# A change to a kernel

A Trainium2 kernel in raw Bass. Each change is traced through the code before it is run; then its result is given, and at the end why.

## The inputs

From the reference program:

~~~python
kernel_name = 'mk_sandwich_d1_jaxref_r4_70ec3f'
~~~

The reference program's inputs, by name, type and shape:

~~~text
L0_attn_x: float32 [4, 1024, 512]
L0_attn_qkv_w: float32 [16, 48]
L0_attn_conv_w0: float32 [8, 1, 3, 3]
L0_attn_conv_b0: float32 [8]
L0_attn_conv_w1: float32 [8, 1, 3, 3]
L0_attn_conv_b1: float32 [8]
L0_attn_proj_w: float32 [16, 16]
L0_attn_proj_b: float32 [16]
L0_attn_ln_w: float32 [16]
L0_attn_ln_b: float32 [16]
L0_ffn_w_gate: int8 [512, 2048]
L0_ffn_w_up: int8 [512, 2048]
L0_ffn_w_down: int8 [2048, 512]
L0_ffn_s_gate: float32 [2048]
L0_ffn_s_up: float32 [2048]
L0_ffn_s_down: float32 [512]
~~~

## The kernel

This version passes the check below. Parts that the changes do not touch are left out, as marked.

~~~python
from contextlib import ExitStack
import concourse.bass as bass
from concourse import mybir
P = 128
B, H, W = 4, 1024, 512
C = 16
HB = C // 2
WIN = 8
INTER = 2048
EPS = 1e-5
ROWS = 512
TILES = B * H // ROWS
NCH = ROWS // (4 * WIN)
EDGE = W // 2
SLICES = 2
NQ = ROWS // P
KB = W // P
MB = INTER // P
QKVL = 4 * P
XSCALE = 2.0 ** 10
SOFTMAX_SCALE = HB ** -0.5
F32 = mybir.dt.float32
F16 = mybir.dt.float16
I8 = mybir.dt.int8
I32 = mybir.dt.int32
ALU = mybir.AluOpType
ACT = mybir.ActivationFunctionType
AX = mybir.AxisListType
UNITS = 4
FIRST_CONSTS = 3
LATER = 9
CASTS = 3 * KB
SETUP_POOL = 4
LAG = 3
SPLITS = 4
ATT_LINKS = 20
def sandwich_kernel(nc, x, qkv_w, conv_w0, conv_b0, conv_w1, conv_b1, proj_w, proj_b, ln_w, ln_b,
                    w_gate, w_up, w_down, s_gate, s_up, s_down, scratch, out):
    with ExitStack() as ctx:
        def sb(name, shape, dt=F32):
            return ctx.enter_context(nc.sbuf_tensor(name, shape, dt))
        def pb(name, shape=(P, 512), dt=F32):
            return ctx.enter_context(nc.psum_tensor(name, list(shape), dt))
        def sem(name):
            return ctx.enter_context(nc.semaphore(name))
        wg = sb("wg", [P, KB, INTER], F16)
        wu = sb("wu", [P, KB, INTER], F16)
        wd = sb("wd", [P, MB, W], F16)
        wqkvl = sb("wqkvl", [P, 4, WIN, C])
        wprev = sb("wprev", [P, WIN, HB])
        wnext = sb("wnext", [P, WIN, HB])
        wproj = sb("wproj", [P, P])
        ident = sb("ident", [P, P])
        pair = sb("pair", [P, P])
        bproj = sb("bproj", [P, C])
        lnw = sb("lnw", [P, C])
        lnb = sb("lnb", [P, C])
        neghalf = sb("neghalf", [P, WIN])
        eps1 = sb("eps1", [P, WIN])
        epsx = sb("epsx", [P, NQ])
        epsc = sb("epsc", [P, 1])
        sgate = sb("sgate", [P, MB])
        sup = sb("sup", [P, MB])
        sdown = sb("sdown", [P, W])
        cbc = sb("cbc", [C, 1])
        pbias = sb("pbias", [P, C])
        msum = sb("msum", [P, 2])
        sprod = sb("sprod", [P, MB])
        top = sb("top", [P, 8])
        ones = sb("ones", [1, P])
        tokens = sb("tokens", [P, WIN + 2])
        xb = sb("xb", [P, WIN, EDGE])
        bst = sb("bst", [P, WIN, 6])
        mv = sb("mv", [P, WIN, 2])
        dmean = sb("dmean", [P, WIN])
        ln1 = sb("ln1", [P, 4, WIN])
        xt = sb("xt", [P, WIN, P])
        qkvl = sb("qkvl", [P, SLICES, WIN, QKVL])
        xl = sb("xl", [P, SLICES, WIN, P])
        prod = sb("prod", [P, 2, 4 * WIN * WIN * HB])
        sum4 = sb("sum4", [P, 2, 1024])
        probs = sb("probs", [P, 2, WIN, WIN, WIN])
        smax = sb("smax", [P, 2, WIN * WIN])
        ssum = sb("ssum", [P, 2 * WIN * WIN])
        attn = sb("attn", [P, 2, WIN, WIN, HB])
        catt = sb("catt", [P, 2, 4, P])
        cent = sb("cent", [P, WIN, WIN, C])
        csq = catt[:].rearrange("p u h (t c) -> p (u h) t c", c=C)
        cvar = sb("cvar", [P, WIN * WIN])
        crs = sb("crs", [P, WIN * WIN])
        ratt = sb("ratt", [P, WIN, C, C])
        early = ratt[:].rearrange("p h c t -> p (h c t)")
        wsm = early[0:C, 0:3 * C]
        wvt = early[0:C, 3 * C:6 * C].rearrange("p (f c) -> p f c", f=3)
        filt = early[0:C, P:P + 2 * HB * 9].rearrange("p (b n) -> p b n", b=2)
        pws = early[0:C, 3 * P:3 * P + C]
        cbr = early[0:C, 4 * P:5 * P]
        spread = early[0:C, 5 * P:6 * P]
        tapped = early[:, 6 * P:7 * P].rearrange("p (s t c) -> p s t c", s=2, t=WIN)
        o1 = sb("o1", [P, NQ, W])
        xr = sb("xr", [P, NQ, W])
        x1 = sb("x1", [P, NQ, W])
        fst = sb("fst", [P, NQ, 6])
        fmv = sb("fmv", [P, 3, NQ, 2])
        frs = sb("frs", [P, 3, 2, NQ])
        yst = sb("yst", [P, NQ, 6])
        xhi = sb("xhi", [P, KB, ROWS], F16)
        xlo = sb("xlo", [P, KB, ROWS], F16)
        gact = sb("gact", [P, 2, ROWS])
        fuse = sb("fuse", [P, 2, ROWS])
        fhi = sb("fhi", [P, SPLITS, ROWS], F16)
        flo = sb("flo", [P, SPLITS, ROWS], F16)
        y = o1
        ps_gate = pb("ps_gate")
        ps_up = pb("ps_up")
        ps_acc = [pb(f"ps_acc{q}") for q in range(NQ)]
        ps_t = pb("ps_t")
        ps_q = pb("ps_q")
        s_const = sem("s_const")
        s_const2 = sem("s_const2")
        s_wload = [sem("s_wload_g"), sem("s_wload_u"), sem("s_wload_d")]
        rows_spread = sem("rows_spread")
        tokens_done = sem("tokens_done")
        blocks_done = sem("blocks_done")
        wvt_done = sem("wvt_done")
        pws_done = sem("pws_done")
        cb_done = sem("cb_done")
        setup_dve = sem("setup_dve")
        bias_done = sem("bias_done")
        top_part = sem("top_part")
        top_row = sem("top_row")
        top_pow2 = sem("top_pow2")
        top_all = sem("top_all")
        scales_set = sem("scales_set")
        lnw_done = sem("lnw_done")
        pool_zero = sem("pool_zero")
        setup_pool = sem("setup_pool")
        w_cast = sem("w_cast")
        t_read = sem("t_read")
        q_read = sem("q_read")
        s_xb = sem("s_xb")
        ln1_chain = sem("ln1_chain")
        ln1_stats = sem("ln1_stats")
        ln1_pair = sem("ln1_pair")
        ln1_var = sem("ln1_var")
        ln1_pool = sem("ln1_pool")
        ln1_rs = sem("ln1_rs")
        xn_done = sem("xn_done")
        xt_tr = sem("xt_tr")
        qkv_done = sem("qkv_done")
        xl_done = sem("xl_done")
        att_chain = sem("att_chain")
        prod_done = sem("prod_done")
        half_done = sem("half_done")
        sub_done = sem("sub_done")
        exp_done = sem("exp_done")
        cat_done = sem("cat_done")
        cat_tr = sem("cat_tr")
        proj_done = sem("proj_done")
        sq_done = sem("sq_done")
        cvar_done = sem("cvar_done")
        crs_chain = sem("crs_chain")
        lnw_chain = sem("lnw_chain")
        crs_done = sem("crs_done")
        cn_done = sem("cn_done")
        ratt_done = sem("ratt_done")
        s_ratt = sem("s_ratt")
        s_o1 = sem("s_o1")
        s_xr = sem("s_xr")
        f_chain = sem("f_chain")
        f_stats = sem("f_stats")
        f_pool = sem("f_pool")
        f_rs = sem("f_rs")
        xr_sum = sem("xr_sum")
        fx_done = sem("fx_done")
        fx_tr = sem("fx_tr")
        xhi_done = sem("xhi_done")
        gate_done = sem("gate_done")
        up_done = sem("up_done")
        silu_done = sem("silu_done")
        fuse_done = sem("fuse_done")
        fhi_done = sem("fhi_done")
        flo_done = sem("flo_done")
        down_done = sem("down_done")
        y_chain = sem("y_chain")
        acc_read = sem("acc_read")
        y_stats = sem("y_stats")
        y_pool = sem("y_pool")
        y_rs = sem("y_rs")
        y_norm = sem("y_norm")
        y_sum = sem("y_sum")
        x1_done = sem("x1_done")
        s_out = sem("s_out")
        x_att = x.rearrange("b (s k h a) (e w) -> (b s) h k (a e) w", s=2, k=NCH, h=WIN, a=4, e=2)
        x_ffn = x.rearrange("b (hi lo s k g) n -> b s hi lo k (g n)", hi=2, lo=HB, s=2, g=2)
        out_ffn = out.rearrange("b (hi lo s k g) n -> b s hi lo k (g n)", hi=2, lo=HB, s=2, g=2)
        r_store = scratch.rearrange("t h (c k) (p w) -> t (k p) (h c) w", c=C, w=C)
        r_load = scratch.rearrange("t h (hi r) n -> t hi r h n", hi=2)
        def bank(i):
            return ps_q if i % 2 == 0 else ps_t
        def bank_read(i):
            return q_read if i % 2 == 0 else t_read
        def need(eng, s, value):
            if not (isinstance(value, int) and value <= 0):
                eng.wait_ge(s, value)
        def uses_of(step):
            if step[0] in ("xt_transpose", "cat_transpose"):
                return 1, 0
            if step[0] == "ln1_fin":
                return 0, 1
            if step[0] in ("qkv", "proj", "fx_transpose"):
                return (0, 1) if step[2] % 2 == 0 else (1, 0)
            return 0, 0
        def uses(steps):
            return [sum(uses_of(s)[i] for s in steps) for i in (0, 1)]
        def attention_steps(ahead):
            p, a, b, c = (1, 0), (1, 1), (2, 0), (2, 1)
            plan = [
                (1, ("qk", a, 0)), (3, ("cat_transpose", p, 0)), (4, ("cat_transpose", p, 1)), (5, ("ln1_stats", 2)),
                (6, ("proj", p, 0)), (6, ("proj", p, 1)), (7, ("qk", a, 1)), (8, ("ln1_fin", 2)),
                (9, ("square", p, 0)), (9, ("square", p, 1)), (10, ("qk", a, 2)), (10, ("ln1_apply", 2, 0)),
                (11, ("cent_var", p)), (11, ("ln1_apply", 2, 1)), (12, ("cent_std", p)), (12, ("qk", a, 3)),
                (13, ("softmax", a, 0)), (14, ("xt_transpose", b, 0)), (14, ("softmax", a, 1)), (14, ("exp", a, 0)),
                (15, ("xt_transpose", b, 1)), (15, ("cent_out", p)),
                (15, ("exp", a, 1)), (16, ("qkv", b, 0)), (16, ("pv", a, 0)), (17, ("qkv", b, 1)),
                (17, ("qkv", b, 2)), (18, ("pv", a, 1)), (18, ("qkv", b, 3)), (19, ("qkv", b, 4)), (20, ("pv", a, 2)),
                (20, ("qkv", b, 5)), (21, ("pv", a, 3)), (21, ("qkv", b, 6)), (22, ("qkv", b, 7)),
                (23, ("pv_sum", a, 2)), (23, ("pv_sum", a, 3)), (23, ("attn_out", a)), (24, ("load_xr", 1)),
                (25, ("qk", b, 0)), (26, ("cat_transpose", a, 0)), (26, ("cat_transpose", a, 1)), (26, ("qk", b, 1)),
                (27, ("qk", b, 2)), (28, ("proj", a, 0)), (27, ("token_bias", b)), (28, ("proj", a, 1)),
                (29, ("square", a, 0)), (29, ("square", a, 1)), (29, ("cent_var", a)), (29, ("xt_transpose", c, 0)),
                (30, ("cent_std", a)), (30, ("xt_transpose", c, 1)), (30, ("qk", b, 3)), (30, ("softmax", b, 0)),
                (31, ("cent_out", a)), (31, ("att_store", 1)), (32, ("qkv", c, 0)), (32, ("exp", b, 0)),
                (33, ("softmax", b, 1)), (33, ("qkv", c, 1)), (34, ("qkv", c, 2)), (35, ("exp", b, 1)),
                (35, ("pv", b, 0)), (35, ("qkv", c, 3)), (36, ("pv", b, 1)), (36, ("qkv", c, 4)),
                (37, ("qkv", c, 5)), (38, ("pv", b, 2)), (38, ("qkv", c, 6)), (39, ("qkv", c, 7)),
                (40, ("ffn_norm1", 1)), (41, ("norm1_add", 1)), (42, ("ffn_norm2", 1)), (42, ("token_bias", c)),
                (42, ("load_xb", 3)), (44, ("pv", b, 3)), (45, ("norm2_apply", 1))]
            if not ahead:
                plan = [(slot + 2 if slot >= 40 else slot, s) for slot, s in plan]
            return [(slot, s) for slot, s in plan if ahead or s[1] not in (2, 3, b, c)]
        def body_steps(first_half=True, ahead=True, before=True):
            plan = attention_steps(ahead) if first_half else []
            if not before:
                p = (1, 0)
                plan = [(0, ("pv", p, 2)), (1, ("pv", p, 3)), (2, ("pv_sum", p, 2)), (3, ("pv_sum", p, 3)),
                        (3, ("attn_out", p))] \
                    + [(max(slot, 5), step) for slot, step in plan]
            else:
                plan = [(0, ("attn_out", (1, 0)))] * first_half \
                    + [(2, ("finish", -1)), (8, ("finish_apply", -1)), (15, ("finish_add", -1, 0)),
                       (17, ("finish_add", -1, 1))] + plan
            plan.append((20, ("keep_x1", 0)))
            steps = []
            for m in range(MB):
                for i, part in enumerate(("gate", "up", "down")):
                    if part != "down":
                        steps.append((part, 0, m))
                    elif m >= LAG:
                        steps.append((part, 0, m - LAG))
                    if part == "down":
                        steps.append(("fuse", 0, m))
                    steps += [s for slot, s in plan if slot == 3 * m + i]
                    if m >= 1 and part != "down":
                        steps.append(("fuse_hi" if part == "gate" else "fuse_lo", 0, m - 1))
            fx = [("fx_transpose", 1, k) for k in range(KB)] if first_half else [None] * KB
            sums = [("pv_sum", (2, 0), u) for u in (2, 3)] if first_half and ahead else [None] * 2
            steps += [fx[0], ("down", 0, MB - 3), ("fuse_hi", 0, MB - 1), ("fuse_lo", 0, MB - 1), sums[0], fx[1],
                      ("down", 0, MB - 2), sums[1], fx[2], fx[3], ("down", 0, MB - 1)]
            return [s for s in steps if s]
        START = [("load_xb", 0), ("ln1_stats", 0), ("blocks", 0), ("ln1_fin", 0), ("scales", 0), ("ln1_apply", 0, 0), ("ln1_apply", 0, 1)] \
            + [("xt_transpose", (0, 0), u) for u in range(2)] \
            + [("qkv", (0, 0), h) for h in range(4)] + [("qk", (0, 0), 0)] \
            + [("qkv", (0, 0), h) for h in range(4, 8)] + [("token_bias", (0, 0))] \
            + [("qk", (0, 0), 1), ("qk", (0, 0), 2), ("qk", (0, 0), 3)] \
            + [("xt_transpose", (0, 1), u) for u in range(2)] + [("qkv", (0, 1), h) for h in range(2)] \
            + [("softmax", (0, 0), 0), ("exp", (0, 0), 0), ("softmax", (0, 0), 1), ("exp", (0, 0), 1)] + [("qkv", (0, 1), h) for h in range(2, 8)] \
            + [("token_bias", (0, 1)), ("load_xb", 1), ("pv", (0, 0), 0), ("cast", 0, 0), ("pv", (0, 0), 1), ("cast", 0, 1)] \
            + [("pv", (0, 0), 2), ("cast", 0, 2), ("pv", (0, 0), 3), ("pv_sum", (0, 0), 2), ("pv_sum", (0, 0), 3),
               ("attn_out", (0, 0)), ("cast", 0, 3)]
        p, a, b, c = (0, 0), (0, 1), (1, 0), (1, 1)
        BEFORE = [("qk", a, 0), ("cat_transpose", p, 0), ("cat_transpose", p, 1), ("ln1_stats", 1), ("proj", p, 0),
                  ("qk", a, 1), ("proj", p, 1), ("ln1_fin", 1), ("square", p, 0), ("square", p, 1), ("qk", a, 2),
                  ("cent_var", p), ("ln1_apply", 1, 0), ("cent_std", p), ("ln1_apply", 1, 1), ("xt_transpose", b, 0),
                  ("qk", a, 3), ("xt_transpose", b, 1), ("softmax", a, 0), ("exp", a, 0), ("cent_out", p), ("softmax", a, 1),
                  ("qkv", b, 0), ("exp", a, 1),
                  ("qkv", b, 1), ("pv", a, 0), ("qkv", b, 2), ("qkv", b, 3), ("cast", 0, 4), ("pv", a, 1),
                  ("qkv", b, 4), ("qkv", b, 5), ("cast", 0, 5), ("pv", a, 2), ("qkv", b, 6), ("qkv", b, 7),
                  ("cast", 0, 6), ("pv", a, 3), ("cast", 0, 7), ("pv_sum", a, 2), ("pv_sum", a, 3), ("attn_out", a), ("token_bias", b), ("load_xr", 0),
                  ("cast", 0, 8), ("qk", b, 0),
                  ("cat_transpose", a, 0), ("cat_transpose", a, 1), ("proj", a, 0), ("proj", a, 1), ("qk", b, 1),
                  ("square", a, 0), ("square", a, 1), ("cent_var", a), ("cent_std", a), ("qk", b, 2), ("cast", 0, 9),
                  ("cent_out", a), ("cast", 0, 10), ("cast", 0, 11), ("att_store", 0), ("xt_transpose", c, 0),
                  ("xt_transpose", c, 1), ("qk", b, 3), ("softmax", b, 0), ("exp", b, 0),
                  ("softmax", b, 1)] \
            + [("qkv", c, h) for h in range(2)] + [("exp", b, 1)] + [("qkv", c, h) for h in range(2, 8)] \
            + [("token_bias", c), ("load_xb", 2), ("pv", b, 0), ("ffn_norm1", 0), ("norm1_add", 0), ("ffn_norm2", 0),
               ("pv", b, 1), ("norm2_apply", 0)] + [("fx_transpose", 0, k) for k in range(KB)]
        FIRST = body_steps(before=False)
        MIDDLE = body_steps()
        LAST2 = body_steps(ahead=False)
        LAST1 = body_steps(first_half=False) + [("finish", 0), ("finish_apply", 0), ("finish_add", 0, 0), ("finish_add", 0, 1)]
        def walk(eng, todo):
            used = [0, 0]
            def run(steps, tile):
                for name, where, *rest in steps:
                    u = uses_of((name, where, *rest))
                    if name in todo:
                        at = tile + where if isinstance(where, int) else (tile + where[0], where[1])
                        skip = isinstance(tile, int) and name == "load_xb" and tile + where >= TILES
                        if not skip:
                            todo[name](at, *rest, used[0], used[1])
                    used[0] += u[0]
                    used[1] += u[1]
            run(START, 0)
            run(BEFORE, 0)
            run(FIRST, 0)
            n, before = uses(MIDDLE), list(used)
            with eng.Fori(1, TILES - 3) as t:
                used[:] = [before[i] + n[i] * (t - 1) for i in (0, 1)]
                run(MIDDLE, t)
            used[:] = [before[i] + n[i] * (TILES - 4) for i in (0, 1)]
            run(MIDDLE, TILES - 3)
            run(LAST2, TILES - 2)
            run(LAST1, TILES - 1)
        block = ctx.enter_context(nc.Block())
        @block.sync
        def _(sp):
            def load_xb(t, *_):
                need(sp, xt_tr, 4 * t)
                need(sp, xl_done, 4 * t)
                for h in range(WIN):
                    src = x_att[t, h] if isinstance(t, int) else x_att[bass.ds(t, 1), h].rearrange("o k p w -> (o k) p w")
                    sp.dma_start(xb[:, h, :], src).then_inc(s_xb, 16)
            def load_xr(t, *_):
                need(sp, x1_done, t)
                if isinstance(t, int) and t == 0:
                    sp.wait_ge(w_cast, 2 * KB)
                for hi in range(2):
                    if isinstance(t, int):
                        src = x_ffn[t // 2, t % 2, hi]
                    else:
                        src = x_ffn[bass.ds(t // 2, 1), bass.ds(t % 2, 1), hi].rearrange("b s lo k n -> (b s lo) k n")
                    dst = xr[:, 2 * hi:2 * hi + 2, :].rearrange("p q n -> p (q n)")
                    sp.dma_start(dst, src).then_inc(s_xr, 16)
            def att_store(t, *_):
                if isinstance(t, int) and t == 0:
                    sp.wait_ge(w_cast, CASTS)
                need(sp, s_out, 32 * (t - 1))
                need(sp, ratt_done, 2 * t + 2)
                dst = r_store[t] if isinstance(t, int) else r_store[bass.ds(t, 1)].rearrange("o p s w -> (o p) s w")
                sp.dma_start(dst, ratt[:].rearrange("p h c w -> p (h c) w")).then_inc(s_ratt, 16)
                for hi in range(2):
                    if hi == 0:
                        sp.wait_ge(s_ratt, 16 * t + 16)
                    elif isinstance(t, int) and t == 1:
                        sp.wait_ge(fx_tr, KB)
                    src = r_load[t, hi] if isinstance(t, int) else r_load[bass.ds(t, 1), hi].rearrange("o r h n -> (o r) h n")
                    dst = o1[:, 2 * hi:2 * hi + 2, :].rearrange("p g (h n) -> p (g h) n", n=P)
                    sp.dma_start(dst, src).then_inc(s_o1, 16)
            def finish_add(t, hi, *_):
                sp.wait_ge(y_sum, NQ * t + 2 * hi + 2)
                if isinstance(t, int):
                    dst = out_ffn[t // 2, t % 2, hi]
                else:
                    dst = out_ffn[bass.ds(t // 2, 1), bass.ds(t % 2, 1), hi].rearrange("b s lo k n -> (b s lo) k n")
                sp.dma_start(dst, y[:, 2 * hi:2 * hi + 2, :].rearrange("p q n -> p (q n)")).then_inc(s_out, 16)
            load_xb(0)
            sp.wait_ge(s_const2, 16 * LATER)
            for staged, w, loaded in zip((x1, xr, o1), (w_gate, w_up, w_down), s_wload):
                rows = w.shape[0] // P
                sp.dma_start(staged[:].rearrange("p q n -> p (q n)").bitcast(I32).rearrange("p (k n) -> p k n", k=rows),
                             w.rearrange("(k p) n -> p k n", p=P)).then_inc(loaded, 16)
            def load_later(t, *_):
                if not (isinstance(t, int) and t == 0):
                    load_xb(t)
            walk(sp, {"load_xb": load_later, "load_xr": load_xr, "att_store": att_store, "finish_add": finish_add})
            sp.wait_ge(s_out, 32 * TILES)
            sp.wait_ge(s_ratt, 16 * TILES)
        @block.tensor
        def _(pe):
            def ln1_fin(t, ut, uq):
                if isinstance(t, int) and t == 0:
                    pe.wait_ge(blocks_done, 1)
                pe.wait_ge(ln1_stats, t + 1)
                need(pe, q_read, uq)
                nc.tensor.matmul(ps_q[:, 0:2 * WIN], pair[:], mv[:].rearrange("p h s -> p (h s)"),
                                 start=True, stop=True).then_inc(ln1_pair, 1)
            def xt_transpose(at, u, ut, uq):
                t, g = at
                pe.wait_ge(xn_done, 2 * t + u + 1)
                need(pe, t_read, ut)
                for i in range(4):
                    mm = nc.tensor.transpose(ps_t[:, P * i:P * i + P], xb[:, 4 * u + i, P * g:P * g + P], ident[:])
                mm.then_inc(xt_tr, 1)
            def qkv(at, h, ut, uq):
                need(pe, bank_read(h), uq if h % 2 == 0 else ut)
                if h == 0:
                    pe.wait_ge(t_read, ut)
                mm = nc.tensor.matmul(bank(h)[:], xt[:, h, :], wqkvl[:].rearrange("p g t c -> p (g t c)"),
                                      start=True, stop=False, skip_group_check=True)
                down = bank(h)[:, 3 * P:4 * P].rearrange("p (t c) -> p t c", t=WIN)[:, :, HB:C]
                if h >= 1:
                    mm = nc.tensor.matmul(down, xt[:, h - 1, :], wprev[:], start=False, stop=(h == WIN - 1),
                                          skip_group_check=True)
                if h + 1 < WIN:
                    mm = nc.tensor.matmul(down, xt[:, h + 1, :], wnext[:], start=False, stop=True,
                                          skip_group_check=True)
                mm.then_inc(qkv_done, 1)
            def cat_transpose(at, u, ut, uq):
                t, g = at
                pe.wait_ge(cat_done, 2 * t + g + 1)
                need(pe, t_read, ut)
                for i in range(4):
                    mm = nc.tensor.transpose(ps_t[:, P * i:P * i + P], qkvl[:, g, 4 * u + i, 3 * P:4 * P], ident[:])
                mm.then_inc(cat_tr, 1)
            def proj(at, u, ut, uq):
                if isinstance(at[0], int) and at == (0, 0):
                    pe.wait_ge(scales_set, 1)
                pe.wait_ge(t_read, ut)
                if u == 0:
                    need(pe, q_read, uq)
                for i in range(4):
                    mm = nc.tensor.matmul(bank(u)[:, P * i:P * i + P], catt[:, u, i, :], wproj[:], start=True, stop=True)
                mm.then_inc(proj_done, 1)
            def fx_transpose(t, k, ut, uq):
                pe.wait_ge(fx_done, NQ * t + NQ)
                need(pe, bank_read(k), uq if k % 2 == 0 else ut)
                for q in range(NQ):
                    mm = nc.tensor.transpose(bank(k)[:, P * q:P * q + P], o1[:, q, P * k:P * k + P], ident[:])
                mm.then_inc(fx_tr, 1)
            def gate_or_up(ps, w, done):
                for k in range(KB):
                    for part, xs in enumerate((xhi, xlo)):
                        mm = nc.tensor.matmul(ps[:], w[:, k, :], xs[:, k, :], start=(k == 0 and part == 0),
                                              stop=(k == KB - 1 and part == 1))
                mm.then_inc(done, 1)
            def gate(t, m, ut, uq):
                if m == 0:
                    pe.wait_ge(t_read, ut)
                    pe.wait_ge(q_read, uq)
                need(pe, silu_done, MB * t + m)
                gate_or_up(ps_gate, wg[:, :, P * m:P * m + P], gate_done)
            def up(t, m, ut, uq):
                need(pe, fuse_done, MB * t + m)
                gate_or_up(ps_up, wu[:, :, P * m:P * m + P], up_done)
            def down(t, m, ut, uq):
                pe.wait_ge(flo_done, MB * t + m + 1)
                if m == 0:
                    need(pe, acc_read, NQ * t)
                for part, f in enumerate((fhi, flo)):
                    for q in range(NQ):
                        mm = nc.tensor.matmul(ps_acc[q][:], f[:, m % SPLITS, P * q:P * q + P], wd[:, m, :],
                                              start=(m == 0 and part == 0), stop=(m == MB - 1 and part == 1))
                mm.then_inc(down_done, 1)
            def blocks(t, ut, uq):
                pe.wait_ge(wvt_done, 3)
                nc.tensor.matmul(ps_acc[0][:, 0:3 * C], spread, wsm, start=True, stop=True)
                nc.tensor.matmul(ps_acc[0][:, 3 * C:6 * C], spread, wvt.rearrange("p f c -> p (f c)"),
                                 start=True, stop=True).then_inc(rows_spread, 1)
            def scales(t, ut, uq):
                pe.wait_ge(pws_done, 1)
                nc.tensor.matmul(ps_acc[1][:, 0:C], spread, pws, start=True, stop=True).then_inc(rows_spread, 1)
                pe.wait_ge(cb_done, 1)
                nc.tensor.matmul(ps_up[:, 0:C], cbr, pws, start=True, stop=True).then_inc(bias_done, 1)
                pe.wait_ge(top_part, 1)
                nc.tensor.transpose(ps_gate[0:1, 0:P], top[:, 0:1], ident[:]).then_inc(top_row, 1)
                pe.wait_ge(top_pow2, 1)
                nc.tensor.matmul(ps_acc[2][:, 0:1], ones[:], top[0:1, 2:3], start=True, stop=True).then_inc(top_all, 1)
            pe.wait_ge(setup_pool, SETUP_POOL)
            todo = {"ln1_fin": ln1_fin, "xt_transpose": xt_transpose, "qkv": qkv, "cat_transpose": cat_transpose,
                    "proj": proj, "fx_transpose": fx_transpose, "gate": gate, "up": up, "down": down,
                    "blocks": blocks, "scales": scales}
            def first_gate(t, m, ut, uq):
                if isinstance(t, int) and t == 0 and m == 0:
                    pe.wait_ge(w_cast, CASTS)
                    pe.wait_ge(scales_set, 1)
                gate(t, m, ut, uq)
# ... lines 479 to 481 left out
        def _(act):
            def ln1_apply(t, u, ut, uq):
                if u == 0:
                    act.wait_ge(ln1_rs, t + 1)
                for h in range(4 * u, 4 * u + 4):
                    a = nc.scalar.activation(xb[:, h, :], xb[:, h, :], ACT.Identity, bias=ln1[:, 3, h:h + 1],
                                             scale=ln1[:, 2, h:h + 1])
                a.then_inc(xn_done, 1)
            def xt_transpose(at, u, ut, uq):
                t, g = at
                act.wait_ge(xt_tr, 4 * t + 2 * g + u + 1)
                nc.scalar.activation(xt[:, 4 * u:4 * u + 4, :].rearrange("p h r -> p (h r)"), ps_t[:],
                                     ACT.Copy).then_inc(t_read, 1)
            def qkv(at, h, ut, uq):
                t, g = at
                act.wait_ge(qkv_done, WIN * (2 * t + g) + h + 1)
                if h == 0:
                    need(act, cat_tr, 2 * (2 * t + g) - 2)
                nc.scalar.activation(qkvl[:, g, h, :], bank(h)[:], ACT.Copy).then_inc(bank_read(h), 1)
            def exp(at, br, ut, uq):
                act.wait_ge(sub_done, 2 * (2 * at[0] + at[1]) + br + 1)
                pr = probs[:, br].rearrange("p w i j -> p (w i j)")
                nc.scalar.activation(pr, pr, ACT.Exp, scale=SOFTMAX_SCALE).then_inc(exp_done, 1)
            def cat_transpose(at, u, ut, uq):
                t, g = at
                act.wait_ge(cat_tr, 2 * (2 * t + g) + u + 1)
                need(act, cvar_done, 2 * t + g)
                nc.scalar.activation(catt[:, u].rearrange("p h r -> p (h r)"), ps_t[:], ACT.Copy).then_inc(t_read, 1)
            def square(at, u, ut, uq):
                act.wait_ge(bank_read(u), uq if u == 0 else ut)
                part = slice(4 * u, 4 * u + 4)
                nc.scalar.activation(csq[:, part].rearrange("p h t c -> p (h t c)"),
                                     cent[:, part].rearrange("p h t c -> p (h t c)"), ACT.Square).then_inc(sq_done, 1)
            def norm2_apply(t, ut, uq):
                act.wait_ge(f_rs, 2 * t + 2)
                for q in range(NQ):
                    nc.scalar.activation(o1[:, q, :], xr[:, q, :], ACT.Identity, bias=frs[:, 1, 1, q:q + 1],
                                         scale=frs[:, 1, 0, q:q + 1]).then_inc(fx_done, 1)
            def fx_transpose(t, k, ut, uq):
                act.wait_ge(fx_tr, KB * t + k + 1)
                nc.scalar.activation(xhi[:, k, :], bank(k)[:], ACT.Copy).then_inc(xhi_done, 1)
            def cent_std(at, ut, uq):
                n = 2 * at[0] + at[1]
                act.wait_ge(cvar_done, n + 1)
                need(act, cn_done, n)
                nc.scalar.activation(crs[:], cvar[:], ACT.Sqrt, bias=epsc[:]).then_inc(crs_done, 1)
            def cast(t, i, ut, uq):
                w, k = i // KB, i % KB
                if k == 0:
                    act.wait_ge(s_wload[w], 16)
                part = slice(k * INTER, k * INTER + INTER)
                staged = (x1, xr, o1)[w][:].rearrange("p q n -> p (q n)").bitcast(I8)
                dst = (wg[:].rearrange("p k n -> p (k n)"), wu[:].rearrange("p k n -> p (k n)"),
                       wd[:].rearrange("p m n -> p (m n)"))[w]
                nc.scalar.activation(dst[:, part], staged[:, part], ACT.Copy).then_inc(w_cast, 1)
            def gate(t, m, ut, uq):
                if isinstance(t, int) and t == 0 and m == 0:
                    act.wait_ge(scales_set, 1)
                act.wait_ge(gate_done, MB * t + m + 1)
                need(act, fuse_done, MB * t + m - 1)
                nc.scalar.activation(gact[:, m % 2, :], ps_gate[:], ACT.Silu,
                                     scale=sgate[:, m:m + 1]).then_inc(silu_done, 1)
            def fuse_hi(t, m, ut, uq):
                act.wait_ge(fuse_done, MB * t + m + 1)
                need(act, down_done, MB * t + m + 1 - SPLITS)
                nc.scalar.activation(fhi[:, m % SPLITS, :], fuse[:, m % 2, :], ACT.Copy).then_inc(fhi_done, 1)
            def finish_apply(t, ut, uq):
                act.wait_ge(y_rs, t + 1)
                for q in range(NQ):
                    nc.scalar.activation(y[:, q, :], y[:, q, :], ACT.Identity, bias=frs[:, 2, 1, q:q + 1],
                                         scale=frs[:, 2, 0, q:q + 1]).then_inc(y_norm, 1)
            def keep_x1(t, ut, uq):
                need(act, y_sum, NQ * t)
                if isinstance(t, int) and t == 0:
                    act.wait_ge(w_cast, CASTS)
                for q in range(NQ):
                    a = nc.scalar.activation(x1[:, q, :], xr[:, q, :], ACT.Identity, bias=frs[:, 0, 1, q:q + 1])
                a.then_inc(x1_done, 1)
# ... lines 560 to 571 left out
            for dst, src in ((sgate, s_gate), (sup, s_up)):
                act.dma_start(dst[:], src.rearrange("(m p) -> p m", p=P),
                              allow_slow_non_contiguous=True).then_inc(s_const2, 16)
            walk(act, {"ln1_apply": ln1_apply, "xt_transpose": xt_transpose, "qkv": qkv, "exp": exp,
                       "cat_transpose": cat_transpose, "square": square, "cent_std": cent_std,
                       "norm2_apply": norm2_apply, "fx_transpose": fx_transpose,
                       "gate": gate, "fuse_hi": fuse_hi, "finish_apply": finish_apply, "keep_x1": keep_x1,
                       "cast": cast})
        @block.gpsimd
        def _(pool):
            def inv_std(rs, nb, var, negmean, eps, chain, base, done, early=False):
                n = rs.shape[1]
                nc.gpsimd.tensor_tensor(rs, var, eps[:, 0:n], ALU.add).then_inc(chain, 1)
                pool.wait_ge(chain, base + 1)
                nc.gpsimd.tensor_tensor(rs, rs, neghalf[:, 0:n], ALU.pow).then_inc(chain, 1)
                pool.wait_ge(chain, base + 2)
                nc.gpsimd.tensor_tensor(nb, negmean, rs, ALU.mult).then_inc(done, 1)
            def ln1_fin(t, ut, uq):
                pool.wait_ge(ln1_var, t + 1)
                pool.wait_ge(q_read, uq + 1)
                inv_std(ln1[:, 2, :], ln1[:, 3, :], ln1[:, 0, :], ln1[:, 1, :], eps1, ln1_pool, 2 * t, ln1_rs)
            def token_bias(at, ut, uq):
                t, g = at
                pool.wait_ge(xn_done, 2 * t + 2)
                need(pool, ratt_done, 2 * t + g - 1)
                src = xb[:, :, P * g:P * g + P].rearrange("p h (t c) -> p h t c", c=C)
                dst = xl[:, g].rearrange("p h (t c) -> p (h t) c", c=C)
                nc.gpsimd.tensor_tensor(xl[:, g].rearrange("p h (t c) -> p h t c", c=C), src,
                                        lnb[:, None, None, :].broadcast_to([P, WIN, WIN, C]),
                                        ALU.add).then_inc(xl_done, 2)
            def halve(n, u, stage):
                pool.wait_ge(prod_done, 2 * UNITS * n + UNITS * stage + u + 1)
                return prod[:, u % 2, :], sum4[:, u % 2, :]
            def sum4_free(n, u, stage):
                links = [2, 4, 7, 9, 13, 15, 17, 19]
                i = UNITS * stage + u - 2
                need(pool, att_chain, ATT_LINKS * n + links[i] if i >= 0 else ATT_LINKS * (n - 1) + links[i])
            def qk(at, u, ut, uq):
                t, g = at
                n = 2 * t + g
                src, dst = halve(n, u, 0)
                sum4_free(n, u, 0)
                s = src.rearrange("p (s c) -> p s c", c=HB)
                nc.gpsimd.tensor_tensor(dst.rearrange("p (s c) -> p s c", c=4), s[:, :, 0:4], s[:, :, 4:8],
                                        ALU.add).then_inc(half_done, 1)
            def pv(at, u, ut, uq):
                t, g = at
                n = 2 * t + g
                src, dst = halve(n, u, 1)
                sum4_free(n, u, 1)
                s = src.rearrange("p (w jc) -> p w jc", jc=WIN * HB)
                nc.gpsimd.tensor_tensor(dst.rearrange("p (w jc) -> p w jc", jc=4 * HB), s[:, :, 0:4 * HB],
                                        s[:, :, 4 * HB:], ALU.add).then_inc(half_done, 1)
            def attn_add(at, ut, uq):
                t, g = at
                pool.wait_ge(att_chain, ATT_LINKS * (2 * t + g) + 20)
                cat = qkvl[:, g, :, 3 * P:4 * P].rearrange("p h (t c) -> p h t c", c=C)
                nc.gpsimd.tensor_tensor(cat[:, :, :, 0:HB], cat[:, :, :, 0:HB], attn[:, 0], ALU.add)
                cat1 = cat[:, :, :, HB:C].rearrange("p h t c -> p t h c")
                nc.gpsimd.tensor_tensor(cat1, cat1, attn[:, 1], ALU.add).then_inc(cat_done, 1)
            def cent_out(at, ut, uq):
                t, g = at
                n = 2 * t + g
# ... lines 635 to 645 left out
            def ffn_norm1(t, ut, uq):
                pool.wait_ge(f_stats, 2 * t + 1)
                need(pool, x1_done, t)
                inv_std(frs[:, 0, 0, :], frs[:, 0, 1, :], fmv[:, 0, :, 1], fmv[:, 0, :, 0], eps1, f_pool, 4 * t, f_rs)
            def ffn_norm2(t, ut, uq):
                pool.wait_ge(f_stats, 2 * t + 2)
                inv_std(frs[:, 1, 0, :], frs[:, 1, 1, :], fmv[:, 1, :, 1], fmv[:, 1, :, 0], epsx, f_pool, 4 * t + 2,
                        f_rs)
            def finish(t, ut, uq):
                pool.wait_ge(y_stats, t + 1)
                inv_std(frs[:, 2, 0, :], frs[:, 2, 1, :], fmv[:, 2, :, 1], fmv[:, 2, :, 0], eps1, y_pool, 2 * t, y_rs)
            def finish_add(t, u, ut, uq):
                pool.wait_ge(x1_done, t + 1)
                for q in range(2 * u, 2 * u + 2):
                    pool.wait_ge(y_norm, NQ * t + q + 1)
                    nc.gpsimd.tensor_tensor(y[:, q, :], y[:, q, :], x1[:, q, :], ALU.add).then_inc(y_sum, 1)
            def fuse_lo(t, m, ut, uq):
                pool.wait_ge(fhi_done, MB * t + m + 1)
                need(pool, down_done, MB * t + m + 1 - SPLITS)
                nc.gpsimd.tensor_tensor(flo[:, m % SPLITS, :], fuse[:, m % 2, :], fhi[:, m % SPLITS, :],
                                        ALU.subtract).then_inc(flo_done, 1)
# ... lines 667 to 686 left out
            def token_bias_first(at, ut, uq):
                if isinstance(at[0], int) and at == (0, 0):
                    pool.wait_ge(s_const2, 16 * LATER)
                token_bias(at, ut, uq)
            def cent_out_first(at, ut, uq):
                if isinstance(at[0], int) and at == (0, 0):
                    pool.wait_ge(lnw_done, 1)
                cent_out(at, ut, uq)
            walk(pool, {"ln1_fin": ln1_fin, "token_bias": token_bias_first, "qk": qk, "pv": pv, "attn_out": attn_add,
                        "cent_out": cent_out_first, "ffn_norm1": ffn_norm1,
                        "ffn_norm2": ffn_norm2, "finish": finish, "finish_add": finish_add, "fuse_lo": fuse_lo})
        @block.vector
        def _(dve):
            def mean_var(st, n, mean, var, chain, base, done, sign, scale=1.0):
                dve.wait_ge(chain, base + 1)
                nc.vector.tensor_tensor(mean, st[:, :, 1], st[:, :, 4], ALU.add)
                nc.vector.tensor_tensor(st[:, :, 0], st[:, :, 1], st[:, :, 4], ALU.subtract)
                nc.vector.tensor_tensor(st[:, :, 3], st[:, :, 2], st[:, :, 5], ALU.add).then_inc(chain, 1)
                dve.wait_ge(chain, base + 2)
                nc.vector.tensor_scalar(mean, mean, 0.5 * sign, None, ALU.mult)
                nc.vector.scalar_tensor_tensor(st[:, :, 0], st[:, :, 0], 0.25 * scale, st[:, :, 0], ALU.mult,
                                               ALU.mult).then_inc(chain, 1)
                dve.wait_ge(chain, base + 3)
                nc.vector.scalar_tensor_tensor(var, st[:, :, 3], scale / n, st[:, :, 0], ALU.mult,
                                               ALU.add).then_inc(done, 1)
            def ln1_stats_(t, ut, uq):
                dve.wait_ge(s_xb, 128 * t + 128)
                for h in range(WIN):
                    a = nc.vector.bn_stats(bst[:, h, :], xb[:, h, :])
                a.then_inc(ln1_chain, 1)
                mean_var(bst, EDGE, mv[:, :, 0], mv[:, :, 1], ln1_chain, 5 * t, ln1_stats, 1.0)
            def ln1_fin(t, ut, uq):
                dve.wait_ge(ln1_pair, t + 1)
                avg = ps_q[:, 0:2 * WIN].rearrange("p (h s) -> p h s", s=2)
                nc.vector.tensor_tensor(dmean[:], mv[:, :, 0], avg[:, :, 0], ALU.subtract).then_inc(ln1_chain, 1)
                dve.wait_ge(ln1_chain, 5 * t + 4)
                nc.vector.tensor_tensor(dmean[:], dmean[:], dmean[:], ALU.mult).then_inc(ln1_chain, 1)
                dve.wait_ge(ln1_chain, 5 * t + 5)
                nc.vector.tensor_tensor(ln1[:, 0, :], dmean[:], avg[:, :, 1], ALU.add).then_inc(ln1_var, 1)
                nc.vector.tensor_scalar(ln1[:, 1, :], avg[:, :, 0], -1.0, None, ALU.mult).then_inc(q_read, 1)
            def window(g, part, br, w):
                v = qkvl[:, g, :, P * part:P * part + P].rearrange("p h (t c) -> p h t c", c=C)
                return v[:, w, :, 0:HB] if br == 0 else v[:, :, w, HB:C]
            def products(at, u, stage, left, right):
                t, g = at
                n = 2 * t + g
                need(dve, half_done, 2 * UNITS * n + UNITS * stage + u - 1)
                for i in range(4):
                    br, w = u // 2, 4 * (u % 2) + i
                    dst = prod[:, u % 2, 512 * i:512 * i + 512].rearrange("p (i j c) -> p i j c", i=WIN, j=WIN)
                    a = nc.vector.tensor_tensor(dst, left(g, br, w), right(g, br, w), ALU.mult)
                a.then_inc(prod_done, 1)
            def reduce_unit(at, u, stage, dst):
                t, g = at
                n = 2 * t + g
                dve.wait_ge(half_done, 2 * UNITS * n + UNITS * stage + u + 1)
                link = ATT_LINKS * n + ([1, 3, 6, 8][u] if stage == 0 else 12 + 2 * u)
                if stage == 0:
                    a = sum4[:, u % 2, :].rearrange("p (s c) -> p s c", c=4)
                    lo, hi, one, two = a[:, :, 0:2], a[:, :, 2:4], a[:, :, 0], a[:, :, 1]
                else:
                    a = sum4[:, u % 2, :].rearrange("p (w jc) -> p w jc", jc=4 * HB)
                    lo, hi, one, two = a[:, :, 0:2 * HB], a[:, :, 2 * HB:], a[:, :, 0:HB], a[:, :, HB:2 * HB]
# ... lines 750 to 752 left out
            def scores_at(u):
                return probs[:, u // 2, 4 * (u % 2):4 * (u % 2) + 4].rearrange("p w i j -> p (w i j)")
            def attn_at(u):
                return attn[:, u // 2, 4 * (u % 2):4 * (u % 2) + 4].rearrange("p w i c -> p (w i) c")
            def qk(at, u, ut, uq):
                t, g = at
                if u == 0 or u == 1 and isinstance(t, int) and at == (0, 0):
                    dve.wait_ge(q_read, uq)
                    dve.wait_ge(t_read, ut)
                if u >= 2:
                    reduce_unit(at, u - 2, 0, scores_at(u - 2))
                products(at, u, 0,
                         lambda g, br, w: window(g, 0, br, w)[:, :, None, :].broadcast_to([P, WIN, WIN, HB]),
                         lambda g, br, w: window(g, 1, br, w)[:, None, :, :].broadcast_to([P, WIN, WIN, HB]))
            def softmax(at, br, ut, uq):
                t, g = at
                n = 2 * t + g
# ... lines 770 to 776 left out
                nc.vector.tensor_tensor(pr, pr, smax[:, br, :, None].broadcast_to([P, WIN * WIN, WIN]),
                                        ALU.subtract).then_inc(sub_done, 1)
            def pv(at, u, ut, uq):
                t, g = at
                n = 2 * t + g
# ... lines 782 to 794 left out
            def pv_sum(at, u, ut, uq):
                reduce_unit(at, u, 1, attn_at(u))
            def attn_out(at, ut, uq):
                t, g = at
                n = 2 * t + g
                dve.wait_ge(att_chain, ATT_LINKS * n + 19)
                o = attn[:].rearrange("p b w i c -> p (b w i) c")
                nc.vector.tensor_tensor(o, o, ssum[:, :, None].broadcast_to([P, 2 * WIN * WIN, HB]),
                                        ALU.mult).then_inc(att_chain, 1)
            def proj(at, u, ut, uq):
                t, g = at
                dve.wait_ge(proj_done, 2 * (2 * t + g) + u + 1)
                need(dve, ratt_done, 2 * t + g)
                nc.vector.tensor_tensor(cent[:, 4 * u:4 * u + 4].rearrange("p h t c -> p (h t) c"),
                                        bank(u)[:].rearrange("p (s c) -> p s c", c=C),
                                        bproj[:, None, :].broadcast_to([P, 4 * WIN, C]), ALU.add).then_inc(bank_read(u), 1)
            def cent_var(at, ut, uq):
                t, g = at
                dve.wait_ge(sq_done, 2 * (2 * t + g) + 2)
                nc.vector.tensor_reduce(cvar[:], csq.rearrange("p h t c -> p (h t) c"), AX.X,
                                        ALU.add).then_inc(cvar_done, 1)
            def cent_out(at, ut, uq):
                t, g = at
                dve.wait_ge(crs_done, 2 * t + g + 1)
                nc.vector.reciprocal(crs[:], crs[:]).then_inc(crs_chain, 1)
                dve.wait_ge(crs_chain, 2 * t + g + 1)
                c = cent[:].rearrange("p h t c -> p (h t) c")
                nc.vector.tensor_tensor(c, c, crs[:, :, None].broadcast_to([P, WIN * WIN, C]),
                                        ALU.mult).then_inc(cn_done, 1)
            def row_stats(src, i, st, chain, base, done, scale=1.0):
                for q in range(NQ):
                    a = nc.vector.bn_stats(st[:, q, :], src[:, q, :])
                a.then_inc(chain, 1)
                mean_var(st, W, fmv[:, i, :, 0], fmv[:, i, :, 1], chain, base, done, -1.0, scale)
            def ffn_norm1(t, ut, uq):
                dve.wait_ge(s_o1, 32 * (t + 1))
                row_stats(o1, 0, fst, f_chain, 6 * t, f_stats)
            def norm1_add(t, ut, uq):
                dve.wait_ge(f_rs, 2 * t + 1)
                dve.wait_ge(s_xr, 32 * t + 32)
                for q in range(NQ):
                    nc.vector.scalar_tensor_tensor(xr[:, q, :], o1[:, q, :], frs[:, 0, 0, q:q + 1], xr[:, q, :],
                                                   ALU.mult, ALU.add).then_inc(xr_sum, 1)
            def ffn_norm2(t, ut, uq):
                dve.wait_ge(xr_sum, NQ * t + NQ)
                row_stats(xr, 1, fst, f_chain, 6 * t + 3, f_stats, XSCALE ** -2)
            def fx_transpose(t, k, ut, uq):
                dve.wait_ge(xhi_done, KB * t + k + 1)
                nc.vector.tensor_tensor(xlo[:, k, :], bank(k)[:], xhi[:, k, :],
                                        ALU.subtract).then_inc(bank_read(k), 1)
            def fuse_step(t, m, ut, uq):
                dve.wait_ge(up_done, MB * t + m + 1)
                dve.wait_ge(silu_done, MB * t + m + 1)
                need(dve, flo_done, MB * t + m - 1)
                nc.vector.scalar_tensor_tensor(fuse[:, m % 2, :], ps_up[:], sup[:, m:m + 1], gact[:, m % 2, :],
                                               ALU.mult, ALU.mult).then_inc(fuse_done, 1)
            def finish(t, ut, uq):
                dve.wait_ge(down_done, MB * t + MB)
                if not (isinstance(t, int) and t == TILES - 1):
                    dve.wait_ge(fx_tr, KB * (t + 2))
                else:
                    dve.wait_ge(s_out, 32 * t)
                for q in range(NQ):
                    nc.vector.tensor_tensor(y[:, q, :], ps_acc[q][:], sdown[:], ALU.mult).then_inc(acc_read, 1)
                dve.wait_ge(acc_read, NQ * t + NQ)
                row_stats(y, 2, yst, y_chain, 3 * t, y_stats)
            nc.vector.memset(ones[:], 1.0).then_inc(wvt_done, 1)
            steps = [0]
            def link(ins):
                steps[0] += 1
                ins.then_inc(setup_dve, 1)
                dve.wait_ge(setup_dve, steps[0])
            dve.wait_ge(s_const, 16 * FIRST_CONSTS)
            for br in range(2):
                f = filt[:, br, :].rearrange("p (c f) -> p f c", f=9)
                part = slice(HB * br, HB * br + HB)
                nc.vector.tensor_tensor(wvt[:, :, part],
                                        wsm[:, None, 2 * C + HB * br:2 * C + HB * br + HB].broadcast_to([C, 3, HB]),
                                        f[:, 3:6, :] if br == 0 else f[:, 1:8:3, :], ALU.mult).then_inc(wvt_done, 1)
            def blocks(t, ut, uq):
                dve.wait_ge(rows_spread, 1)
                dve.wait_ge(tokens_done, 1)
                rows = ps_acc[0][:, 0:6 * C].rearrange("p (f c) -> p f c", c=C)
                def marked(dst, f, chans, s):
                    n = chans.stop - chans.start
                    return nc.vector.tensor_tensor(dst, rows[:, f, None, chans].broadcast_to([P, WIN, n]),
                                                   tokens[:, s:s + WIN, None].broadcast_to([P, WIN, n]), ALU.mult)
# ... lines 882 to 891 left out
            def scales(t, ut, uq):
                dve.wait_ge(s_const2, 16 * LATER)
                for mat, mean, done in ((pws, msum[0:C, 0:1], pws_done), (pbias[:], msum[:, 1:2], setup_dve)):
                    link(nc.vector.tensor_reduce(mean, mat, AX.X, ALU.add))
                    link(nc.vector.tensor_scalar(mean, mean, 1.0 / C, None, ALU.mult))
                    if mat is pws:
                        nc.vector.tensor_scalar(mat, mat, mean, None, ALU.subtract).then_inc(done, 1)
                    else:
                        link(nc.vector.tensor_scalar(mat, mat, mean, None, ALU.subtract))
                nc.vector.tensor_copy(cbr, cbc[:].broadcast_to([C, P])).then_inc(cb_done, 1)
# ... lines 902 to 922 left out
                dve.wait_ge(scales_set, 1)
            walk(dve, {"ln1_stats": ln1_stats_, "ln1_fin": ln1_fin, "qk": qk, "softmax": softmax, "pv": pv,
                       "attn_out": attn_out, "proj": proj, "cent_var": cent_var, "cent_out": cent_out,
                       "ffn_norm1": ffn_norm1, "norm1_add": norm1_add, "ffn_norm2": ffn_norm2,
                       "fx_transpose": fx_transpose, "fuse": fuse_step, "pv_sum": pv_sum,
                       "finish": finish, "blocks": blocks, "scales": scales})
_INS = ["L0_attn_x", "L0_attn_qkv_w", "L0_attn_conv_w0", "L0_attn_conv_b0", "L0_attn_conv_w1", "L0_attn_conv_b1",
        "L0_attn_proj_w", "L0_attn_proj_b", "L0_attn_ln_w", "L0_attn_ln_b", "L0_ffn_w_gate", "L0_ffn_w_up",
        "L0_ffn_w_down", "L0_ffn_s_gate", "L0_ffn_s_up", "L0_ffn_s_down"]
def kernel(**inputs):
# ... lines 933 to 938 left out
    for name in _INS:
# ... lines 940 to 943 left out
        args.append(nc.dram_tensor(f"in_{name}", a.shape, _mybir.dt.from_np(a.dtype), kind="ExternalInput").ap())
    scratch = nc.dram_tensor("attn_rows", (TILES, WIN, C * NCH, P), F32, kind="Internal").ap()
    out = nc.dram_tensor("out_x", (B, H, W), F32, kind="ExternalOutput").ap()
# ... lines 947 to 950 left out
~~~

## The check

Each version is built for the chip and then run in the instruction-level simulator with its race detector on. The run must end, and the outputs must be finite and agree with the reference within bounds. A version can fail by a data race, a semaphore race, a deadlock, NaN or inf, wrong values, a read of memory that it has not written, or a refusal by the build. The simulator fills memory that was never written with NaN and refuses most reads of bytes that still belong to an earlier tile. The race detector takes semaphore waits and drains, with what follows from them, as order. Queue order serves between TensorE's matmuls and transposes, except in the row-tile case below; on another engine it does not order a compute instruction's write after an earlier compute instruction's read, whatever the distance. It also counts as data races, when nothing orders them, two engines on one PSUM bank and 32-partition quadrant, reads included; two matmuls from different row tiles of one tiling mode into one bank and quadrant; and two Pool instructions in which different Q7 cores both read or both write the same 16 partitions, the cores being counted from each operand's start partition. A wait on an engine's compute instruction covers its earlier compute instructions. Most reads of SBUF or PSUM bytes last written under another tensor's name are refused, padding included.

## Change 1, to the kernel above

~~~diff
--- before.py
+++ after.py
@@ -216,26 +216,25 @@
         def attention_steps(ahead):
             p, a, b, c = (1, 0), (1, 1), (2, 0), (2, 1)
             plan = [
-                (1, ("qk", a, 0)), (3, ("cat_transpose", p, 0)), (4, ("cat_transpose", p, 1)), (5, ("ln1_stats", 2)),
-                (6, ("proj", p, 0)), (6, ("proj", p, 1)), (7, ("qk", a, 1)), (8, ("ln1_fin", 2)),
+                (1, ("qk", a, 0)), (3, ("cat_transpose", p, 0)), (4, ("cat_transpose", p, 1)), (6, ("proj", p, 0)),
+                (6, ("proj", p, 1)), (6, ("ln1_stats", 2)), (7, ("qk", a, 1)), (8, ("ln1_fin", 2)),
                 (9, ("square", p, 0)), (9, ("square", p, 1)), (10, ("qk", a, 2)), (10, ("ln1_apply", 2, 0)),
                 (11, ("cent_var", p)), (11, ("ln1_apply", 2, 1)), (12, ("cent_std", p)), (12, ("qk", a, 3)),
-                (13, ("softmax", a, 0)), (14, ("xt_transpose", b, 0)), (14, ("softmax", a, 1)), (14, ("exp", a, 0)),
-                (15, ("xt_transpose", b, 1)), (15, ("cent_out", p)),
-                (15, ("exp", a, 1)), (16, ("qkv", b, 0)), (16, ("pv", a, 0)), (17, ("qkv", b, 1)),
+                (13, ("softmax", a, 0)), (13, ("xt_transpose", b, 0)), (14, ("softmax", a, 1)), (14, ("xt_transpose", b, 1)),
+                (15, ("cent_out", p)), (15, ("exp", a, 0)), (15, ("exp", a, 1)), (16, ("qkv", b, 0)), (16, ("pv", a, 0)), (17, ("qkv", b, 1)),
                 (17, ("qkv", b, 2)), (18, ("pv", a, 1)), (18, ("qkv", b, 3)), (19, ("qkv", b, 4)), (20, ("pv", a, 2)),
                 (20, ("qkv", b, 5)), (21, ("pv", a, 3)), (21, ("qkv", b, 6)), (22, ("qkv", b, 7)),
                 (23, ("pv_sum", a, 2)), (23, ("pv_sum", a, 3)), (23, ("attn_out", a)), (24, ("load_xr", 1)),
-                (25, ("qk", b, 0)), (26, ("cat_transpose", a, 0)), (26, ("cat_transpose", a, 1)), (26, ("qk", b, 1)),
-                (27, ("qk", b, 2)), (28, ("proj", a, 0)), (27, ("token_bias", b)), (28, ("proj", a, 1)),
+                (25, ("qk", b, 0)), (26, ("cat_transpose", a, 0)), (26, ("qk", b, 1)),
+                (27, ("cat_transpose", a, 1)), (27, ("qk", b, 2)), (28, ("proj", a, 0)), (27, ("token_bias", b)), (28, ("proj", a, 1)),
                 (29, ("square", a, 0)), (29, ("square", a, 1)), (29, ("cent_var", a)), (29, ("xt_transpose", c, 0)),
                 (30, ("cent_std", a)), (30, ("xt_transpose", c, 1)), (30, ("qk", b, 3)), (30, ("softmax", b, 0)),
-                (31, ("cent_out", a)), (31, ("att_store", 1)), (32, ("qkv", c, 0)), (32, ("exp", b, 0)),
-                (33, ("softmax", b, 1)), (33, ("qkv", c, 1)), (34, ("qkv", c, 2)), (35, ("exp", b, 1)),
+                (31, ("cent_out", a)), (31, ("att_store", 1)), (32, ("qkv", c, 0)),
+                (33, ("softmax", b, 1)), (33, ("qkv", c, 1)), (34, ("qkv", c, 2)), (34, ("exp", b, 0)), (35, ("exp", b, 1)),
                 (35, ("pv", b, 0)), (35, ("qkv", c, 3)), (36, ("pv", b, 1)), (36, ("qkv", c, 4)),
                 (37, ("qkv", c, 5)), (38, ("pv", b, 2)), (38, ("qkv", c, 6)), (39, ("qkv", c, 7)),
                 (40, ("ffn_norm1", 1)), (41, ("norm1_add", 1)), (42, ("ffn_norm2", 1)), (42, ("token_bias", c)),
-                (42, ("load_xb", 3)), (44, ("pv", b, 3)), (45, ("norm2_apply", 1))]
+                (42, ("load_xb", 3)), (44, ("pv", b, 3)), (46, ("norm2_apply", 1))]
             if not ahead:
                 plan = [(slot + 2 if slot >= 40 else slot, s) for slot, s in plan]
             return [(slot, s) for slot, s in plan if ahead or s[1] not in (2, 3, b, c)]
~~~

### Trace

1. Hunks, in order. Only the `plan` list of `attention_steps` changes.
 - `ln1_stats 2` goes from slot 5 to 6, behind `proj p,1` (DVE order; `bst`, `mv`, `s_xb`, `ln1_chain`).
 - `xt_transpose b,0` goes from slot 14 to 13, `b,1` from 15 to 14, and `exp a,0` from 14 to 15, behind `cent_out p` (PE and ACT order; `ps_t`, `xt`, `probs`).
 - `cat_transpose a,1` goes from 26 to 27, behind `qk b,1` (`ps_t`, `catt`, `cat_tr`, `t_read`).
 - `exp b,0` goes from 32 to 34 (ACT; `probs`, `exp_done`).
 - `norm2_apply 1` goes from 45 to 46 (ACT; `o1`, `xr`, `frs`, `fx_done`).

2. `ln1_stats` behind `proj`. On DVE, `proj` waits for `proj_done`, which needs the PE transposes of slots 3 and 4, the ACT copies and the PE matmuls. None of those waits on `ln1_stats`. PE reaches `ln1_fin` at slot 8, with `pe.wait_ge(ln1_stats, t + 1)`, after both `proj` steps. DVE has issued the statistics by then. Is `mv` rewritten too early? Its last readers are the previous tile's PE pair matmul and DVE `dmean`. DVE waited on `ln1_pair` and on `ln1_chain` 5t+4 in that tile, which covers both. No cycle and no unguarded write appear here.

3. Bank counters. `uses_of` counts `ps_t` and `ps_q` drains in list order, and every engine walks the same list, so reordered steps get consistent numbers. At slots 13 to 15 only the two `xt_transpose` steps use `ps_t`. `softmax`, `exp` and `cent_out` return (0, 0). Their mutual order is kept: b,0 takes ut, b,1 takes ut+1, then `qkv b,0`. PE holds b,1 with `need(pe, t_read, ut)` until ACT has drained b,0.

4. Is `xt` overwritten by ACT before its last reader? The readers are PE's `qkv a` matmuls. ACT's own `qkv a` steps waited on `qkv_done` up to the eighth of that group, far earlier in the walk. That wait closes it. Readiness of `xb` is `pe.wait_ge(xn_done, 2 * t + u + 1)`; `ln1_apply 2,1` at slot 11 precedes slot 13 on ACT, so the increment does not stand behind the transposes.

5. `exp a,0` at slot 15. ACT waits `sub_done`, which DVE posts in `softmax a,0` at slot 13. The body of `softmax` is partly left out, but its printed tail increments `sub_done`, and the order of the two DVE softmax steps is unchanged. `pv a,0` at slot 16 on DVE follows both `exp` steps in the list as before. ACT's intervening steps are the b transposes, which depend on PE and `xn_done` only. DVE `cent_out p` needs `crs_done` from `cent_std` at slot 12, issued by ACT before either moved step. No cycle.

6. `cat_transpose a,1` behind `qk b,1`. `qk` with u = 1 in a body tile has no `t_read` wait, so its numbers do not move. `qk b,0` at slot 25 stands before both transposes in either version. `proj a,0` at 28 still finds both transposes before it, and `pe.wait_ge(t_read, ut)` covers both ACT copies into `catt`. ACT's overwrite of `catt`/`csq` has `need(act, cvar_done, 2 * t + g)`. PE runs `gate`/`up` between them, guarded by their own semaphores. The engine that runs `qk b,1` waits on half/product chains between DVE and Pool, independent of `cat_tr`.

7. `exp b,0` at slot 34, after `qkv c,2`. ACT's `qkv c` waits on `qkv_done`; PE's `qkv c,1` waits on bank drains that ACT made in its earlier step. `pv b,0` is at slot 35, listed after `exp b,1`. DVE `softmax b,1` at 33 precedes. Pool is not involved before `pv`. Nothing there needs `exp_done` sooner on the printed lines; the omitted lines of `pv` run at slot 35 or later.

8. `norm2_apply 1` in slot 46. The loop in `body_steps` is `for m in range(MB)` with i in 0..2, so slots run from 0 to 3·15+2 = 47. With `ahead` true, 46 is m = 15, i = 1, emitted behind `up`. ACT then has `gate 15`, `fuse_hi 14`, `norm2_apply`, before `fx_transpose`. FIRST and MIDDLE are therefore served.

9. With `ahead` false, is it still emitted? The line is `plan = [(slot + 2 if slot >= 40 else slot, s) for slot, s in plan]`. Slot 46 becomes 48. The filter `s[1] not in (2, 3, b, c)` keeps it, as s[1] is 1. The emission `steps += [s for slot, s in plan if slot == 3 * m + i]` never compares with 48, since the maximum is 47. Formerly 45 became 47 and was emitted. So LAST2 holds no `norm2_apply` at all. The neighbours 40, 41, 42 become 42, 43, 44 and remain.

10. Consequence in numbers. TILES = 4·1024/512 = 8. `norm2_apply` runs for tile 0 in BEFORE, tile 1 in FIRST, tiles 2 to 5 in the `Fori(1, 5)` loop, and tile 6 in `run(MIDDLE, TILES - 3)` (5+1). LAST2 runs at tile 6 and should serve tile 7. `fx_done` is incremented only there, four per tile, so it ends at 28.
 LAST2 still has `("fx_transpose", 1, k)`, because `first_half` is true. PE executes `pe.wait_ge(fx_done, NQ * t + NQ)` with t = 7, which is 32. No other instruction can supply the missing 4. LAST1 has `first_half=False`, so it contains no `norm2_apply` either.

11. What follows: PE stops at `fx_transpose 7,0`, before `down 6,13`. ACT waits for `fx_tr` ≥ 29 and DVE for `xhi_done`. SP waits for later `s_out`. Dropping the step takes away no wait that another instruction would race through first, since PE blocks before reading the un-normalised `o1`.

12. Weighing. The reorderings of steps 2 to 7 stay ordered by semaphores on the printed lines. The lost `norm2_apply` of tile 7 is certain on every schedule. The forecast is a hang in the second-last tile's body, with PE waiting for `fx_done` 32 while it stays at 28.

Verdict before the run: it deadlocks (chance of passing: 2 in 100).

### Result

The version deadlocked.

~~~text
DeadlockException: Deadlock detected!
simulate(): machine quiescent with 10 timeline(s) still parked — deadlock:
  The program has branches, so an instruction said to be still to come may never run.
  Core 0: PE is stuck at I-2910 (EventSemaphore, just before kernel.py:429): fx_done (Sem158) is 28 and must be >= 32. Everything found on this core that adds to it has run; ACT I-4321 (Activation, kernel.py:517) is the last in program order.
  Core 0: PL is stuck at I-5489 (EventSemaphore, just before kernel.py:664): fhi_done (Sem165) is 111 and must be >= 112. ACT I-4470 (Activation, kernel.py:546) would add 1, but comes 2 instructions after I-4467, where ACT is stuck; 16 more instructions would add to it.
  Core 0: SP is stuck at I-265 (DMACopy, kernel.py:366): y_sum (Sem174) is 24 and must be >= 26. PL I-5511 (TensorTensor, kernel.py:660) would add 1, but comes 14 instructions after I-5489, where PL is stuck; 7 more instructions would add to it.
  Core 0: DVE is stuck at I-7539 (TensorTensor, kernel.py:842): xhi_done (Sem160) is 28 and must be >= 29. ACT I-4467 (Activation, kernel.py:521) would add 1, but ACT is stuck at it; 3 more instructions would add to it.
  Core 0: ACT is stuck at I-44
~~~

## Trying a fix

Steps 9 and 10 found this fault. The message's PE line, fx_done 28 against 32, is tile 7's missing four increments. A repair must emit the step in LAST2; capping the shift at slot 47 does so and keeps slot 46 elsewhere.

~~~diff
--- before.py
+++ after.py
@@ -237,5 +237,5 @@
                 (42, ("load_xb", 3)), (44, ("pv", b, 3)), (46, ("norm2_apply", 1))]
             if not ahead:
-                plan = [(slot + 2 if slot >= 40 else slot, s) for slot, s in plan]
+                plan = [(min(slot + 2, 3 * MB - 1) if slot >= 40 else slot, s) for slot, s in plan]
             return [(slot, s) for slot, s in plan if ahead or s[1] not in (2, 3, b, c)]
         def body_steps(first_half=True, ahead=True, before=True):
~~~

3 * MB - 1 is 47, so only slot 46 meets the cap, and LAST2 emits norm2_apply where the passing kernel did. ACT then brings fx_done to 32 before PE's transposes. Slots 40, 41 and 42 still become 42, 43 and 44. The remaining risk is a race in the other moves, which the hang could hide in the last tiles; their printed waits follow the same counts, so this weighs little. Chance of passing: 94 in 100.

The patched version passed the check.

The pass confirms that keeping the step inside the emitted slots ends the hang; the patched version was not run on a chip. It is a cure: tile 7's normalisation is issued again, with no order added. It gives up only the later place in LAST2, where the step keeps slot 47 as before the change. The loop in `body_steps` could also be mended, since it still drops any slot above 47 without an error.

## Why change 1 failed

The rule comes from the code: `body_steps` emits a plan entry only where `slot == 3 * m + i`, so a shifted slot has to stay at or below 3·15+2. Before the change the latest entry stood in slot 45, and the shift by two just fitted. Nothing else guarded the step.

A chip would be harmed too (not run there): the instructions that would raise `fx_done` are absent from the program, and the Trainium skill's page on debugging hangs names unsatisfiable semaphore waits as a cause.

The trace in hindsight. Step 9 decided it, and step 10's count held.

Step 11 is false in "SP waits for later `s_out`". SP is parked on `y_sum`, in `finish_add` for t = 6, hi = 0, where `NQ * t + 2 * hi + 2` is 26.

Step 5 is false in "ACT's intervening steps are the b transposes". `gate` with m = 5 also comes before `exp a,0` on ACT, and waits on `gate_done` and `fuse_done`.

Step 6 is false in "PE runs `gate`/`up` between them". Between slots 26 and 27 PE runs `gate` with m = 9, and no `up`.

Step 7 is too wide in "Pool is not involved before `pv`". Pool runs `fuse_lo` with m = 10 between slots 34 and 35, after `exp b,0` in the list and before `pv b,0`. It waits on `fhi_done` and `down_done`, and not on `exp_done`.

Steps 5 and 7 lean on partly unprinted `softmax` and `pv` bodies. The patched version keeps every slot that change 1 set in the full plan, so its pass supports those moves together, though none was tested alone.

To carry over. When a step moves in a slot-numbered plan, apply every later slot shift to it in each variant and compare the result with the last slot the emitting loop reaches. A step dropped there takes its semaphore increments with it.
